# A change to a kernel

A Trainium2 kernel in raw Bass. Each change is traced through the code before it is run; then its result is given, and at the end why.

## The inputs

From the reference program:

~~~python
kernel_name = 'mk_flamingo_gated_d2_seqx_r8_715ac1'
~~~

The reference program's inputs, by name, type and shape:

~~~text
x: float32 [8, 128, 256]
ctx_2048: float32 [8, 128, 256]
g_xattn: float32 [2]
g_ffn: float32 [2]
L0_xattn_Wq: float32 [256, 256]
L0_xattn_bq: float32 [256]
L0_xattn_Wk: float32 [256, 256]
L0_xattn_bk: float32 [256]
L0_xattn_Wv: float32 [256, 256]
L0_xattn_bv: float32 [256]
L0_xattn_Wo: float32 [256, 256]
L0_xattn_bo: float32 [256]
L0_ffn_router_w: float32 [256, 8]
L0_ffn_gate_w: float32 [8, 256, 512]
L0_ffn_up_w: float32 [8, 256, 512]
L0_ffn_down_w: float32 [8, 512, 256]
L1_xattn_q_w: float32 [256, 256]
L1_xattn_q_b: float32 [256]
L1_xattn_k_w: float32 [256, 256]
L1_xattn_k_b: float32 [256]
L1_xattn_v_w: float32 [256, 256]
L1_xattn_v_b: float32 [256]
L1_xattn_k_img_w: float32 [256, 256]
L1_xattn_k_img_b: float32 [256]
L1_xattn_v_img_w: float32 [256, 256]
L1_xattn_v_img_b: float32 [256]
L1_xattn_o_w: float32 [256, 256]
L1_xattn_o_b: float32 [256]
L1_xattn_norm_q_w: float32 [256]
L1_xattn_norm_k_w: float32 [256]
L1_xattn_norm_k_img_w: float32 [256]
L1_ffn_ln1_w: float32 [256]
L1_ffn_ln2_w: float32 [256]
L1_ffn_wq: float32 [256, 2048]
L1_ffn_wk: float32 [256, 2048]
L1_ffn_wv: float32 [256, 2048]
L1_ffn_wo: float32 [2048, 256]
L1_ffn_gate_w: float32 [16, 256]
L1_ffn_eg_w: float32 [16, 176, 256]
L1_ffn_eu_w: float32 [16, 176, 256]
L1_ffn_ed_w: float32 [16, 256, 176]
L1_ffn_sg_w: float32 [352, 256]
L1_ffn_su_w: float32 [352, 256]
L1_ffn_sd_w: float32 [256, 352]
~~~

## The kernel

This version passes the check below. Parts that the changes do not touch are left out, as marked.

~~~python
from contextlib import ExitStack
import concourse.bass as bass
from concourse import mybir
F32 = mybir.dt.float32
F32R = mybir.dt.float32r
BF16 = mybir.dt.bfloat16
ALU = mybir.AluOpType
ACT = mybir.ActivationFunctionType
AX = mybir.AxisListType
B, S, D = 8, 128, 256
P = 128
T = B * S
C = D // P
XH, XD = 16, 16
AH, AD = 16, 128
# ... lines 16 to 22 left out
CTX = 4
# ... lines 24 to 40 left out
def after(eng, sem, n):
    if isinstance(n, int) and n <= 0:
        return
    eng.wait_ge(sem, n)
def build(nc, ctx_d, x_d, wx_d, vec_d, col_d, gate_d, rw0_d, rw1_d, moe0_d, moe1_d, attn_d, attnv_d, out_d):
    stack = ExitStack()
    with stack:
# ... lines 48 to 52 left out
        X = sb("X", [P, B, D])
# ... lines 54 to 89 left out
        class Xb:
            def __init__(m, n, where):
                def buf(name, *shape):
                    return sb(f"x{n}_{name}", [P, *shape], where=where)
# ... lines 94 to 100 left out
                m.mx, m.rden, m.cx = buf("mx", XH), buf("rden", XH), buf("cx", XH, XD)
# ... lines 102 to 149 left out
        araw = [sb(f"araw{i}", [P, 3 * D], where=l1) for i in range(2)]
        ah = [sb(f"ah{i}", [P, 3 * D], F32R, l1) for i in range(2)]
        al = [sb(f"al{i}", [P, 3 * D], F32R, l1) for i in range(2)]
        avraw = sb("avraw", [P, C, 2 * AD], where=l1)
        avh = sb("avh", [P, C, 2 * AD], F32R, l1)
        avl = sb("avl", [P, C, 2 * AD], F32R, l1)
# ... lines 156 to 176 left out
        qT_ = [sb(f"aqT{i}", [P, T], where=g) for i in range(2)]
        kT_ = [sb(f"akT{i}", [P, T], where=g) for i in range(2)]
# ... lines 179 to 202 left out
        dve_chain, pool_chain = sem("dve_chain"), sem("pool_chain")
        phase_end = sem("phase_end")
        class Xs:
            def __init__(s, n):
# ... lines 207 to 214 left out
                s.sub_done = sem(f"x{n}_sub_done")
# ... lines 216 to 269 left out
        aw_in = [sem("aw_in0"), sem("aw_in1")]
        av_in, av_split = sem("av_in"), sem("av_split")
        aw_split, ring_done, ring_act, ring_dve, ahi_done = (
            sem(k) for k in ("aw_split", "ring_done", "ring_act", "ring_dve", "ahi_done"))
        masked, aexp_done, norm_done, wo_done = (sem(k) for k in ("masked", "aexp_done", "norm_done", "wo_done"))
        block = stack.enter_context(nc.Block())
        def pool_wait(pool, sm_, n):
            after(pool, sm_, n)
            if not isinstance(n, int):
                pool.sem_inc(pool_turns, 1)
# ... lines 280 to 282 left out
        def fill(n, bank):
            for _ in range(n):
# ... lines 285 to 288 left out
            return nc.tensor.matmul(out, wl_, xh_, start=False, stop=last, **kw)
        def steps():
            return range(-3, B + 1)
        def has(b):
            return 0 <= b < B
        def first_turns(n):
            first = [("V", 0, "D")] if n == -1 else []
            early = [(name, 2, reader) for name, reader in (("K", "A"), ("V", "D")) if n == -1]
            late = [] if n == 0 else [("K", n + 2, "A")], [] if n in (-2, 0) else [("V", n + 2, "D")]
            def routed(*bs):
                return [("F", b, "A") for b in bs]
            last, end = n == B - 1, n == B
            return [*first, *(routed(0, 1) if last else []), ("cxT", n - 1, "A"), *((f"P{i}", n, "A") for i in range(4)),
                    *(routed(4) if end else []), ("O", n - 1, "D"), *late[0], ("oT", n, "A"), ("Q", n + 2, "A"), *late[1],
                    *(routed(2, 3) if last else []), ("cx", n, "D"), ("xT", n + 3, "A"), *early, *(routed(5, 6, 7) if end else [])]
        def second_turns(n):
            ins = {B - 4: [0], B - 3: [1], B - 2: [2], B - 1: [3]}.get(n, [])
            return [*([("Q2", 0, "D")] if n == -1 else []), ("Q", n + 2, "A"), ("cxT", n - 1, "A"), *((f"P{i}", n, "A") for i in range(4)),
                    ("xT", n + 3, "A"), *(("F", b, "D") for b in ins), ("O", n - 1, "D"), ("oT", n, "A"),
                    *([("Q2", n + 2, "D")] if n > -2 else []), ("cx", n, "D"),
                    *(("F", b, "D") for b in {B - 1: [4], B: [5, 6, 7]}.get(n, []))]
        def turns_of(L):
# ... lines 311 to 317 stand in the diff
            w, out = which * D, PS[:, si % 4, :]
            for c in cs:
                m = three(pe, out, ah[par][:, w + c * P:w + (c + 1) * P], al[par][:, w + c * P:w + (c + 1) * P],
                          tTh[:, c, half * HALF:(half + 1) * HALF], tTl[:, c, half * HALF:(half + 1) * HALF], c == 0, c == C - 1)
            if c == C - 1:
                m.then_inc(ring_done, 1)
        def value_product(pe, k, si, ts=range(2)):
            for t in ts:
                t0 = (2 * k + t) * S
                for c in range(C):
                    m = three(pe, PS[:, si % 4, t * 2 * AD:(t + 1) * 2 * AD], tTh[:, c, t0:t0 + S], tTl[:, c, t0:t0 + S],
                              avh[:, c, :], avl[:, c, :], c == 0, c == C - 1)
            if t == 1:
                m.then_inc(ring_done, 1)
        def router_product(b):
            for c in range(C):
                m = nc.tensor.matmul(PS[:, 2, b * E0:(b + 1) * E0], rT[:, c, b * S:(b + 1) * S], rw[:, c, 0:E0], start=(c == 0), stop=(c == C - 1))
            return m
        def xattn_pe(pe, L):
            s, m_ = xs[L], xbs[L]
            half_of = {"K": (0, 0), "VQ"[1 - L]: (0, D), "VQ"[L]: (1, 0), "O": (1, D)}
# ... lines 339 to 341 left out
            def read(name, b):
                reader = turns[L][turn_no[L][name, b]][2]
                pe.wait_ge(s.act_free if reader == "A" else s.dve_free, reads_no[L][name, b])
            def bank(name, b):
                k = turn_no[L][name, b]
                if k >= 4:
                    read(*turns[L][k - 4][:2])
                return turn_bank(L, name, b)
            def rows_to_columns(name, b, src):
                out = bank(name, b)
                for c in range(C):
                    m = nc.tensor.transpose(out[:, c * P:(c + 1) * P], src[:, c * P:(c + 1) * P], ident[:, :])
# ... lines 354 to 357 left out
            def columns(name, b, src):
                out = bank(name, b)
                for o in range(C):
                    for c in range(C):
                        m = nc.tensor.matmul(out[:, o * P:(o + 1) * P], weights(name, c, o * P, (o + 1) * P), src[:, c, :], start=(c == 0), stop=(c == C - 1))
                m.then_inc(s.turn_done, 1)
            def rows(name, b, src):
                out = bank(name, b)
                for c in range(C):
                    m = nc.tensor.matmul(out[:, 0:D], src[:, c, :], weights(name, c, 0, D), start=(c == 0), stop=(c == C - 1))
                m.then_inc(s.turn_done, 1)
            def keys(b):
                pe.wait_ge(s.ctx_in[b % CTX], 16 * (b // CTX + 1))
                if b == 0:
                    pe.wait_ge(wx_in[0][0], 16)
                columns("K", b, m_.cT[b % CTX])
# ... lines 374 to 382 left out
            def scores(b):
# ... lines 384 to 386 left out
                after(pe, s.sub_done, 2 * b)
# ... lines 388 to 400 left out
            def values(b):
                read("P3", b)
                if L == 0:
                    read("V", b)
                out = bank("oT", b)
                for h in range(XH):
                    r0, k = 32 * (h % 4), h // 4
                    v = m_.v17[:, b % 3, h, :] if L == 0 else V1[:, b, h, :]
                    place = 4 * (h % HT // 2) + 2 * (h // HT) + h % 2
                    m = nc.tensor.matmul(out[r0:r0 + XD + 1, k * S:(k + 1) * S], v, m_.probT[:, place, :], start=True, stop=True)
                m.then_inc(s.turn_done, 1)
            def values_back(b):
                read("oT", b)
                out = bank("cx", b)
# ... lines 415 to 417 left out
            def values_columns(b):
                read("cx", b)
                rows_to_columns("cxT", b, m_.cx[:, :, :].rearrange("p h d -> p (h d)"))
            def output(b):
                read("cxT", b)
                rows("O", b, m_.cxT)
# ... lines 424 to 438 left out
            if L == 0:
# ... lines 440 to 442 left out
                for n in steps():
# ... lines 444 to 462 left out
                    if has(n + 2) and n != 0:
                        keys(n + 2)
                    if has(n):
                        values(n)
# ... lines 467 to 475 left out
                    if last:
                        pe.wait_ge(late_in, 48)
                        pe.wait_ge(s.sub_done, 2 * B)
# ... lines 479 to 482 left out
                        router(3)
                        routed_turn(6)
                        for b in range(4, 7):
                            router(b)
                        routed_turn(7)
                    if has(n + 3):
                        normed(n + 3)
                    if n == -1:
                        keys(2)
                        rows("V", 2, m_.cT[2])
                return
            pe.wait_ge(Es.kv_free, 2 * B)
            pe.wait_ge(Es.kt_free, B)
            fill(4, 7)
            for n in steps():
                if has(n + 1):
                    scores(n + 1)
                if n == -1:
                    query_squares(0)
                if has(n + 2):
                    queries(n + 2)
# ... lines 504 to 511 stand in the diff
                if has(n + 3):
                    normed(n + 3)
                if B - 4 <= n < B:
                    input_turn(n - B + 4)
                if has(n - 1):
                    output(n - 1)
                if has(n):
                    values(n)
# ... lines 520 to 540 stand in the diff
            s, m_ = xs[L], xbs[L]
            def turn(name, b):
                act.wait_ge(s.turn_done, turn_no[L][name, b] + 1)
                return turn_bank(L, name, b)
            def copy(name, b, dst, n):
                nc.scalar.activation(dst, turn(name, b)[:, 0:n], ACT.Copy).then_inc(s.act_free, 1)
            def columns(name, b, dst):
                copy(name, b, dst[:, :, :].rearrange("p c s -> p (c s)"), D)
            def keys(b):
                k = turn("K", b)
                for c in range(C):
                    for odd in range(2):
                        m = nc.scalar.activation(m_.k2T[b % 2][:, c, odd, :], k[:, c * P:(c + 1) * P], ACT.Identity,
                                                 bias=masked_bk[:, c, odd:odd + 1], scale=pair_rows[:, odd:odd + 1])
                m.then_inc(s.act_free, 1)
            def queries(b):
                q = turn("Q", b)
                for c in range(C):
                    part = q[:, c * P:(c + 1) * P]
                    if L:
                        nc.scalar.activation(m_.sq[:, c, :], part, ACT.Square, bias=col("bq1", c))
                        m = nc.scalar.activation(m_.qT[b % 2][:, c, :], part, ACT.Identity, bias=scaled_bq[:, c:c + 1], scale=col("nq1", c))
# ... lines 563 to 565 left out
            def exps(b, g):
                act.wait_ge(s.sub_done, 2 * b + g + 1)
# ... lines 568 to 571 left out
            def pt(b, i):
                copy(f"P{i}", b, m_.probT[:, 4 * i:4 * i + 4, :].rearrange("p t s -> p (t s)"), 4 * S)
# ... lines 574 to 582 left out
            def value_rows_back(n):
                copy("oT", n, m_.oT[:, :, :].rearrange("p k s -> p (k s)"), 4 * S)
            def routed(b):
                nc.scalar.activation(rT[:, :, b * S:(b + 1) * S], turn("F", b)[:, 0:D].rearrange("p (c s) -> p c s", c=C), ACT.Copy).then_inc(s.act_free, 1)
            if L == 0:
                for n in steps():
# ... lines 589 to 600 left out
                    if n == -1:
                        keys(1)
# ... lines 603 to 605 left out
                    if has(n + 2) and n not in (-1, 0):
                        keys(n + 2)
# ... lines 608 to 614 left out
                    if n == -1:
                        columns("xT", 2, m_.xT)
                        keys(2)
# ... lines 618 to 644 left out
        def mean_square(src, tmp, dst):
            return nc.vector.tensor_tensor_reduce(out=tmp, in0=src, in1=src, scale=1.0 / D, scalar=RMS_EPS, op0=ALU.mult, op1=ALU.add, accum_out=dst)
# ... lines 647 to 653 left out
        def power(pool, norm, b0=0):
            use = [(n, a) for n, a, _ in POWERS].index((norm, b0))
# ... lines 656 to 658 left out
        def powered(dve, norm, b0=0):
            dve.wait_ge(rstd_done, 1 + [(n, a) for n, a, _ in POWERS].index((norm, b0)))
# ... lines 661 to 670 left out
        def input_rows(eng, b):
            eng.wait_ge(in_power_done, 1 + [b0 <= b < b1 for b0, b1 in INPUTS].index(True))
            eng_ = nc.gpsimd if b < MOST else nc.vector
            eng_.tensor_scalar(FX[:, b, :], X[:, b, :], mv[:, b, 0:1], in_rstd[:, b:b + 1], ALU.subtract, ALU.mult).then_inc(n_done if b < MOST else n_last, 1)
        def input_high(act, b):
            act.wait_ge(xs[1].turn_done, turn_no[1]["F", b] + 1)
# ... lines 677 to 679 left out
        def input_low(dve, b):
            dve.wait_ge(thi_done, b + 1)
            for c in range(C):
                m = nc.vector.scalar_tensor_tensor(out=tTl[:, c, b * S:(b + 1) * S], in0=turn_bank(1, "F", b)[:, c * P:(c + 1) * P], scalar=col("ln1", c),
                                                   in1=tTh[:, c, b * S:(b + 1) * S].bitcast(F32), op0=ALU.mult, op1=ALU.subtract)
# ... lines 685 to 690 left out
        def ln_scale(out, src, b, eng=None):
            return (eng or nc.vector).tensor_scalar(out, src, mv[:, b, 0:1], rstd[:, b:b + 1], ALU.subtract, ALU.mult)
        def xattn_dve(dve, L, ch, rest_of_rows=None):
            s, m_ = xs[L], xbs[L]
            def turn(name, b):
                dve.wait_ge(s.turn_done, turn_no[L][name, b] + 1)
                return turn_bank(L, name, b)
            def values(b):
                nc.vector.tensor_tensor(m_.v17[:, b % 3, :, 0:XD], turn("V", b)[:, 0:D].rearrange("p (h d) -> p h d", d=XD),
                                        vec("bv0").rearrange("p (h d) -> p h d", d=XD), ALU.add).then_inc(s.dve_free, 1)
            def softmax(b, g):
# ... lines 702 to 705 left out
                nc.vector.tensor_tensor(m_.prob[b % 2][:, 8 * g:8 * g + 8, :], sc, m8.unsqueeze(2).broadcast_to([P, 8, S]), ALU.subtract).then_inc(s.sub_done, 1)
            def normalise(b):
                o = turn("cx", b).rearrange("p (h d) -> p h d", d=32)
                ch.link(nc.vector.reciprocal(m_.rden[:, :].unsqueeze(2), o[:, :, XD:XD + 1]))
                nc.vector.tensor_tensor(m_.cx[:, :, :], o[:, :, 0:XD], m_.rden[:, :].unsqueeze(2).broadcast_to([P, XH, XD]), ALU.mult).then_inc(s.dve_free, 1)
            def query_mean(b):
                nc.vector.tensor_scalar(q_mean[:, b:b + 1], turn("Q2", b)[:, 0:1], XD / D, XD * RMS_EPS, ALU.mult, ALU.add).then_inc(s.dve_free, 1)
            def output(b):
                o = turn("O", b)
                dve.wait_ge(s.res_done, b + 1)
                nc.vector.scalar_tensor_tensor(out=X[:, b, :], in0=o[:, 0:D], scalar=tg[:, L:L + 1], in1=X[:, b, :], op0=ALU.mult, op1=ALU.add).then_inc(s.dve_free, 1)
                dve.wait_ge(s.dve_free, reads_no[L]["O", b])
                stats = nc.vector.bn_stats(st[:, b, :], X[:, b, :])
                if L and b + 1 in [b1 for _, b1 in INPUTS]:
                    ch.link(stats)
                    input_moments(ch, [b1 for _, b1 in INPUTS].index(b + 1))
                elif L == 0 and b in (EARLY - 1, MOST - 1, MOST, B - 1):
# ... lines 723 to 726 left out
            if L == 0:
                for n in steps():
                    if has(n + 1):
                        softmax(n + 1, 0)
                    if n == -1:
                        values(0)
# ... lines 733 to 736 left out
                    if has(n + 2) and n not in (-2, 0):
                        values(n + 2)
                    if n == -1:
                        values(2)
                    if n == B - 2:
                        output(n - 1)
                    if n == B - 1:
                        moments(ch, MOST, MOST + 1)
                    if has(n):
                        normalise(n)
                    if n + EARLY in range(EARLY, B):
                        rest_of_rows(n + EARLY)
                    if n == MOST - 1:
                        moments(ch, 0, EARLY)
                    if n == MOST:
                        moments(ch, EARLY, MOST)
                    if n == B - 1:
                        routed_row(MOST)
                moments(ch, MOST + 1, B)
                routed_row(B - 1)
                return
            for n in steps():
                if has(n + 1):
                    softmax(n + 1, 0)
                if n == -1:
                    query_mean(0)
                if has(n + 1):
                    softmax(n + 1, 1)
                if n == -1:
# ... lines 766 to 774 stand in the diff
                    input_low(dve, 5)
                    input_rows(dve, B - 1)
                    input_low(dve, 6)
# ... lines 778 to 784 stand in the diff
        def routing_constants():
            for e in range(E0):
                nc.gpsimd.memset(tile_starts[:, e:e + 1], float(e * P))
                if e:
                    nc.gpsimd.memset(upto[:, e, 0:e], float(P))
                nc.gpsimd.memset(upto[:, e, e:], 0.0)
            for j in range(SLOTS):
                nc.gpsimd.memset(tile_ids[:, j:j + 1], float(j))
            for e in range(E0):
                nc.gpsimd.memset(rank8[:, e:e + 1], float(E0 - e))
        def xattn_pool(pool, L):
            s, m_ = xs[L], xbs[L]
            def normed(b):
                if b >= 2:
                    pool.wait_ge(s.turn_done, turn_no[L]["xT", b - 2] + 1)
                powered(pool, *group(("ln1", "ln3")[L], b))
                ln_scale(m_.xn[b % 2][:, :], X[:, b, :], b, nc.gpsimd).then_inc(s.ln_done, 1)
            def residual(b):
                pool.wait_ge(s.bo_scaled, 1)
                pool.wait_ge(s.ln_done, b + 1)
                nc.gpsimd.tensor_tensor(X[:, b, :], X[:, b, :], vec(f"bo{L}"), ALU.add).then_inc(s.res_done, 1)
# ... lines 806 to 813 left out
            def queries(b):
                pool.wait_ge(s.dve_free, reads_no[L]["Q2", b])
# ... lines 816 to 823 left out
            if L:
                queries(0)
                queries(1)
            residual(0)
            for n in range(B):
                if not L and n + 3 in range(EARLY, B):
                    power(pool, "ln1", n + 3)
                if not L and n == 2:
                    routing_constants()
                if L and n == 1:
                    power(pool, "ln3", EARLY)
                if n + 3 < B:
                    normed(n + 3)
                if L and n + 2 < B:
                    masked_keys(n + 2)
                    queries(n + 2)
                if n + 1 < B:
                    residual(n + 1)
                if not L and n in (EARLY, MOST):
                    b0 = n // MOST * EARLY
                    power(pool, "ln2", b0)
# ... lines 845 to 850 stand in the diff
                    input_rows(pool, n - 3)
                if L and n == 5:
                    input_rows(pool, 2)
                    input_rows(pool, 3)
        def xattn_sp(sp):
            s = xs[0]
            def load(b):
                if b >= CTX:
                    sp.wait_ge(s.turn_done, turn_no[0]["V", b - CTX] + 1)
                sp.dma_start(xb0.cT[b % CTX][:, :, :], ctx_d[b]).then_inc(s.ctx_in[b % CTX], 16)
            def expert_weights(e):
                sp.dma_start(WE[:, e, :], moe0_d[e]).then_inc(Es.w_in, 16)
            def weights(i, half):
                sp.dma_start(WX[i][:, half, :, :], wx_d[i, half]).then_inc(wx_in[i][half], 16)
            def rows(part):
                b0, b1 = X_PARTS[part]
                sp.dma_start(X[:, b0:b1, :], x_d[b0:b1].rearrange("b s d -> s b d")).then_inc(x_in[part], 16)
            rows(0)
            sp.dma_start(cols[:, :, :].rearrange("p a c -> p (a c)"), col_d).then_inc(col_in, 16)
            load(0)
            weights(0, 0)
# ... lines 872 to 902 left out
        def is_shared(j):
            return isinstance(j, int) and j < SJ
        def acc(half, c):
            return PS[:, 4 + 2 * half + c, :]
        def is_last_tile(j):
            return isinstance(j, int) and j == J1 - 1
# ... lines 909 to 913 left out
        def moe_pe(pe):
# ... lines 915 to 960 left out
            def down(u, half, par, split):
                pe.wait_ge(s.w_split, split)
# ... lines 963 to 972 left out
            def down_in_rows(u, half, par, split):
                pe.wait_ge(s.w_split, split)
# ... lines 975 to 980 left out
            def tile(j, par, cnt):
                pe.wait_ge(s.w_split, 4 * j + 2)
                for half in range(2):
# ... lines 984 to 992 left out
                    elif half:
                        down(u - 1, 0, par, 4 * j + 4)
                    elif not is_first(j):
                        down(u - 1, 1, 1 - par, 4 * j)
                if isinstance(j, int) and j == SJ - 2:
# ... lines 998 to 1004 left out
        def moe_act(act):
# ... lines 1006 to 1016 left out
            def tile(j, par, cnt):
# ... lines 1018 to 1035 left out
                if isinstance(j, int) and j == SJ - 2:
# ... lines 1037 to 1040 left out
        def moe_dve(dve, ch):
# ... lines 1042 to 1059 left out
            def logits():
# ... lines 1061 to 1064 left out
                v.tensor_tensor(lg[:, :, :].rearrange("p (g k) e -> p g k e", k=2), scores, most.unsqueeze(3).broadcast_to([P, 4, 2, E1]), ALU.subtract).then_inc(s.lg_out, 1)
# ... lines 1066 to 1085 left out
            for half in range(2):
                dve.wait_ge(wo_done, AH + half)
                for k, c in enumerate((1, 0)):
# ... lines 1089 to 1102 left out
            for u, steps_ in enumerate(((logits,), (probabilities, largest), (chosen, weights), (), (), ())):
# ... lines 1104 to 1109 left out
        def moe_pool(pool):
            s = f1
            def split(j, par, a0, a1, k):
                nc.gpsimd.tensor_copy(wh[par][:, a0:a1], wraw[par][:, a0:a1]).then_inc(s.w_split, 1)
                pool_wait(pool, s.w_split, 4 * j + k + 1)
                nc.gpsimd.tensor_tensor(wl[par][:, a0:a1], wraw[par][:, a0:a1], wh[par][:, a0:a1].bitcast(F32), ALU.subtract).then_inc(s.w_split, 1)
            def tile(j, par, cnt):
                pool_wait(pool, s.w_in[par], 16 * cnt + 16)
                early = isinstance(j, int) and j < 2
                if not early:
                    pool_wait(pool, s.u_done, 2 * j - 2)
                split(j, par, 0, 2 * D, 0)
                if not early:
                    pool_wait(pool, s.d_done, 2 * j - 2)
                split(j, par, 2 * D, 3 * D, 2)
# ... lines 1125 to 1162 left out
        def is_last(j):
            return isinstance(j, int) and j == SLOTS - 1
        def is_first(j):
            return isinstance(j, int) and j == 0
        def is_second(j):
            return isinstance(j, int) and j == 1
        def tile_rows(d, j):
            return d.rearrange("(j p) n -> j p n", p=P)[bass.ds(j, 1), :, :].rearrange("a p n -> (a p) n")
        def ffn_pe(pe):
            s = Es
            pe.wait_ge(xs[0].act_free, reads_no[0]["F", B - 1])
            router_product(B - 1).then_inc(s.lg_done, 1)
            def keys_values(i):
                b = KEYS[i]
                after(pe, s.kv_free, 2 * i - 4 if i < MOST else 0)
                for c in range(C):
                    src = xb0.cT[b % CTX][:, c, :] if i < CTX else rT[:, c, b * S:(b + 1) * S]
                    m = nc.tensor.matmul(kv_bank(i), src, WX[1][:, 0, c, :], start=(c == 0), stop=(c == C - 1))
# ... lines 1181 to 1268 left out
        def low_weights(eng, e, mat, c, done):
            eng.tensor_tensor(wgl[mat][:, c, :], expert_columns(e, mat, c), wgh[mat][:, c, :].bitcast(F32), ALU.subtract).then_inc(done, 1)
# ... lines 1271 to 1436 left out
        def ffn_pool(pool):
# ... lines 1438 to 1444 left out
            def low_parts(j):
                e = pool.value_load(ex[0:1, bass.ds(j, 1)], min_val=0, max_val=E0 - 1)
                pool_wait(pool, s.w_high, 4 * j + 2)
                low_weights(nc.gpsimd, e, 0, 1, s.w_low[1])
                pool_wait(pool, s.w_high, 4 * j + 3)
# ... lines 1450 to 1471 left out
        def ffn_sp(sp):
# ... lines 1473 to 1478 left out
            def tile(j, par, i):
                if not is_first(j) and not (isinstance(j, int) and j + 2 >= SLOTS):
# ... lines 1481 to 1494 left out
        PRE_RING, PER_RING, PRE_RA, PRE_RD, PER_R = 8, 12, 6, 2, 6
        LOOPS = (AH - 4) // 4
        def attn_pe(pe):
            def proj(h, par, which, half, si):
                head_product(pe, h, par, which, half, si)
            def values(k, si):
                value_product(pe, k, si)
            def pairs(lhs, rhs, half, si):
# ... lines 1503 to 1505 left out
                m.then_inc(ring_done, 1)
            def turn(h, half, si):
# ... lines 1508 to 1510 left out
                m.then_inc(ring_done, 1)
            def wo(h, par, last=False):
                pe.wait_ge(aw_split, 4 * h + 4)
                for half in range(2):
                    for c in range(C):
                        w0 = 2 * D + c * P
                        m = three(pe, acc(half, c), ah[par][:, w0:w0 + P], al[par][:, w0:w0 + P],
# ... lines 1518 to 1520 left out
            def head(h, place, pair, first=False):
                si, par, n = PRE_RING, place % 2, 1 - place % 2
                a, d = PRE_RA + PER_R * h, PRE_RD + PER_R * h
                pe.wait_ge(ring_act, a)
                pe.wait_ge(ring_dve, d if first else d - 2)
                pairs(qT_[par], kT_[par], 0, si)
                pe.wait_ge(aw_split, 4 * h + 6)
                proj(h + 1, n, 0, 0, si + 1)
                pe.wait_ge(ring_dve, d if first else d - 1)
                pairs(qT_[par], kT_[par], 1, si + 2)
                pe.wait_ge(ring_dve, d)
                proj(h + 1, n, 0, 1, si + 3)
                if not first:
                    wo(h - 1, n)
                pe.wait_ge(ring_dve, d + 1)
                proj(h + 1, n, 1, 0, si + 4)
                pe.wait_ge(ring_act, a + 1)
                proj(h + 1, n, 1, 1, si + 5)
                pe.wait_ge(ring_dve, d + 2)
                turn(h, 0, si + 6)
                pe.wait_ge(ring_act, a + 2)
                turn(h, 1, si + 7)
                if pair is not None:
                    pe.wait_ge(av_split, 2 * pair + 2)
                    for u in range(2):
                        pe.wait_ge(ring_dve, d + 3 + u)
                        values(2 * par + u, si + 8 + u)
                for half in range(2):
                    pe.wait_ge(ring_act, a + 3 + half)
                    if pair is None:
                        pe.wait_ge(ring_dve, d + 3 + half)
                    pairs(v4[:, place, :], pT, half, si + (8 if pair is None else 10) + half)
# ... lines 1553 to 1556 left out
                        nc.tensor.matmul(acc(b // 4, c)[:, b % 4 * S:(b % 4 + 1) * S], Z[:, b, c * P:(c + 1) * P], ident[:, :], start=False, stop=True, skip_group_check=True)
            def last_head(h, par):
                si, a, d = PRE_RING - 2, PRE_RA + PER_R * h - 2, PRE_RD + PER_R * h
                pe.wait_ge(ring_act, a)
                pe.wait_ge(ring_dve, d - 2)
                pairs(qT_[par], kT_[par], 0, si)
                pairs(qT_[par], kT_[par], 1, si + 1)
                pe.wait_ge(ring_dve, d)
                wo(h - 1, 1 - par)
                residual(0, 2)
                turn(h, 0, si + 2)
                residual(2, 4)
                turn(h, 1, si + 3)
                for half in range(2):
                    pe.wait_ge(ring_dve, d + 1 + half)
                    pe.wait_ge(ring_act, a + 1 + half)
                    pairs(v4[:, h % 4, :], pT, half, si + 4 + half)
                residual(4, B)
                pe.wait_ge(ring_dve, d + 4)
                wo(h, par, True)
            pe.wait_ge(ring_act, 1)
            pe.wait_ge(xs[1].dve_free, reads_no[1]["F", B - 1])
# ... lines 1579 to 1586 stand in the diff
            pe.wait_ge(xs[1].act_free, sum(r == "A" for _, _, r in turns[1]))
            open_acc()
            head(0, 0, 1, True)
            with pe.Fori(0, LOOPS) as i:
                for k in range(1, 5):
                    head(4 * i + k, k % 4, 2 * i + k // 2 + 1)
            head(AH - 3, 1, AH // 2 - 1)
            head(AH - 2, 2, None)
            last_head(AH - 1, 1)
        def attn_act(act):
            def copy(dst, half, r, si, done):
                act.wait_ge(ring_done, r + 1)
                nc.scalar.activation(dst[:, half * HALF:(half + 1) * HALF], PS[:, si % 4, :], ACT.Copy).then_inc(done, 1)
            def exps(h, half):
                act.wait_ge(masked, 2 * h + half + 1)
                for t in range(4):
                    b = 4 * half + t
                    nc.scalar.activation(sm[:, b, :], sm[:, b, :], ACT.Exp, bias=nmx[:, b:b + 1], scale=AD ** -0.5,
                                         accum_out=sums[:, b:b + 1]).then_inc(aexp_done, 1)
            def values(k, place, r, si):
                act.wait_ge(ring_done, r + 1)
                nc.scalar.activation(v4[:, place:place + 2, 2 * k * S:(2 * k + 2) * S].rearrange("p s (t d) -> p s t d", d=AD),
                                     PS[:, si % 4, :].rearrange("p (t s d) -> p s t d", s=2, d=AD), ACT.Copy).then_inc(ring_act, 1)
            def head(h, place, last=False, makes_values=True):
                par, n, late = place % 2, 1 - place % 2, 2 if last else 0
                r, si = PRE_RING + h * PER_RING - late, PRE_RING - late
                at, vt = (2, 4) if last else (6, 10 if makes_values else 8)
                for half in range(2):
                    exps(h, half)
                    if not last:
                        copy(qT_[n], half, r + 1 + 2 * half, si + 1 + 2 * half, ring_act)
                for half in range(2):
                    copy(pT, half, r + at + half, si + at + half, ring_act)
                if makes_values:
                    for u in range(2):
                        values(2 * par + u, (place // 2 * 2 + 2) % 4, r + 8 + u, si + 8 + u)
# ... lines 1623 to 1636 stand in the diff
                    head(4 * i + k, k % 4)
            head(AH - 3, 1)
            head(AH - 2, 2, makes_values=False)
            head(AH - 1, 3, True, False)
        def attn_dve(dve, ch):
            v = nc.vector
            def keys(dst, half, r, si):
                dve.wait_ge(ring_done, r + 1)
                v.tensor_copy(dst[:, half * HALF:(half + 1) * HALF], PS[:, si % 4, :]).then_inc(ring_dve, 1)
            def low_part(h, half, si):
                dve.wait_ge(ahi_done, 2 * h + half + 1)
                cols = slice(half * HALF, (half + 1) * HALF)
                split_lo(oTl[:, cols], PS[:, si % 4, :], oTh[:, cols]).then_inc(ring_dve, 1)
            def mask(h, half, r, si, d):
                dve.wait_ge(ring_done, r + 1)
                part = sm[:, 4 * half:4 * half + 4, :]
                v.tensor_tensor(part, PS[:, si % 4, :].rearrange("p (t s) -> p t s", s=S),
                                causal[:, :].unsqueeze(1).broadcast_to([P, 4, S]), ALU.add).then_inc(ring_dve, 1)
                dve.wait_ge(ring_dve, d + 1)
                m4 = nmx[:, 4 * half:4 * half + 4]
                ch.link(v.tensor_reduce(m4, part, AX.X, ALU.max))
                v.tensor_scalar(m4, m4, -(AD ** -0.5), None, ALU.mult).then_inc(masked, 1)
            def norm(h, half):
                dve.wait_ge(aexp_done, 8 * h + 4 * half + 4)
                part = sm[:, 4 * half:4 * half + 4, :]
                r4 = rsum[:, 4 * half:4 * half + 4]
                ch.link(v.reciprocal(r4, sums[:, 4 * half:4 * half + 4]))
                v.tensor_tensor(part, part, r4.unsqueeze(2).broadcast_to([P, 4, S]), ALU.mult).then_inc(norm_done, 1)
            def head(h, par, last=False, with_values=True):
                n, late = 1 - par, 2 if last else 0
                r, si, d = PRE_RING + h * PER_RING - late, PRE_RING - late, PRE_RD + PER_R * h
                step, vt = (1, 4) if last else (2, 10 if with_values else 8)
                for half in range(2):
                    mask(h, half, r + step * half, si + step * half, d + half)
                for half in range(2):
                    norm(h, half)
                if not last:
                    for half in range(2):
                        keys(kT_[n], half, r + 4 + half, si + 4 + half)
# ... lines 1676 to 1682 stand in the diff
            with dve.Fori(0, LOOPS) as i:
                ch.base, ch.n = start + i * steps, 0
                for k in range(1, 5):
                    head(4 * i + k, k % 2)
            ch.leave(start, steps, LOOPS)
# ... lines 1688 to 1718 stand in the diff
            input_power(pool, 3)
            input_power(pool, 4)
            power(pool, "ln4")
            pool.wait_ge(xs[1].dve_free, reads_no[1]["O", B - 1])
            nc.gpsimd.memset(causal[:, :], 0.0).then_inc(const_done, 1)
            pool.wait_ge(const_done, 4)
            nc.gpsimd.affine_select(out=causal[:, :], in_=causal[:, :], compare_op=ALU.is_ge, fill=NEG, base=0,
                                    pattern=[[-1, S]], channel_multiplier=1).then_inc(const_done, 1)
            head(1, 1, 0, True, 1)
            powered(pool, "ln4")
            for b in range(B):
                ln_scale(Z[:, b, :], X[:, b, :], b, nc.gpsimd).then_inc(z_done, 1)
            with pool.Fori(1, AH // 2 - 1) as i:
                head(2 * i, 0, i)
                head(2 * i + 1, 1, i, pair=i + 1)
            head(AH - 2, 0, AH // 2 - 1)
            head(AH - 1, 1, AH // 2 - 1)
        def attn_sp(sp):
            def load(par, src):
                sp.dma_start(araw[par][:, :], src).then_inc(aw_in[par], 16)
            def load_values(m):
                after(sp, av_split, 2 * m)
                sp.dma_start(avraw[:, :, :].rearrange("p c n -> p (c n)"), attnv_d[bass.ds(m, 1), :, :].rearrange("a p n -> (a p) n")).then_inc(av_in, 16)
            def load_heads(i):
                for par in range(2):
                    sp.wait_ge(aw_split, 4 * (2 * i + par) - 4)
# ... lines 1745 to 1755 left out
        def _(sp):
# ... lines 1757 to 1766 left out
        def _(pool):
# ... lines 1768 to 1790 left out
        def _(act):
# ... lines 1792 to 1801 left out
        def _(pe):
# ... lines 1803 to 1810 left out
        def _(dve):
# ... lines 1812 to 1908 left out
~~~

## The check

Each version is built for the chip and then run in the instruction-level simulator with its race detector on. The run must end, and the outputs must be finite and agree with the reference within bounds. A version can fail by a data race, a semaphore race, a deadlock, NaN or inf, wrong values, a read of memory that it has not written, or a refusal by the build. The simulator fills memory that was never written with NaN and refuses most reads of bytes that still belong to an earlier tile. The race detector takes semaphore waits and drains, with what follows from them, as order. Queue order serves between TensorE's matmuls and transposes, except in the row-tile case below; on another engine it does not order a compute instruction's write after an earlier compute instruction's read, whatever the distance. It also counts as data races, when nothing orders them, two engines on one PSUM bank and 32-partition quadrant, reads included; two matmuls from different row tiles of one tiling mode into one bank and quadrant; and two Pool instructions in which different Q7 cores both read or both write the same 16 partitions, the cores being counted from each operand's start partition. A wait on an engine's compute instruction covers its earlier compute instructions. Most reads of SBUF or PSUM bytes last written under another tensor's name are refused, padding included.

## Change 1, to the kernel above

~~~diff
--- before.py
+++ after.py
@@ -311,7 +311,10 @@
             return [turn for n in steps() for turn in (first_turns, second_turns)[L](n) if has(turn[1])]
         turns = [turns_of(L) for L in range(2)]
         turn_no = [{(name, b): k for k, (name, b, _) in enumerate(order)} for order in turns]
-        reads_no = [{(name, b): sum(r == reader for _, _, r in order[:k + 1]) for k, (name, b, reader) in enumerate(order)} for order in turns]
+        reads = [list(order) for order in turns]
+        early_norm = reads[1].pop(turn_no[1]["cx", B - 2])
+        reads[1].insert(turn_no[1]["O", B - 3], early_norm)
+        reads_no = [{(name, b): sum(r == reader for _, _, r in order[:k + 1]) for k, (name, b, reader) in enumerate(order)} for order in reads]
         def turn_bank(L, name, b):
             return PS[:, 4 + turn_no[L][name, b] % 4, :]
         def head_product(pe, h, par, which, half, si, cs=range(C)):
@@ -504,8 +507,7 @@
                 if has(n - 1):
                     values_columns(n - 1)
                 if n == B:
-                    pe.wait_ge(av_split, 2)
-                    value_product(pe, 0, 2, (0,))
+                    head_product(pe, 0, 0, 1, 0, 1, (0,))
                 if has(n):
                     for i in range(4):
                         pt(n, i)
@@ -520,21 +522,25 @@
                 if has(n + 2) and n > -2:
                     query_squares(n + 2)
                 if n == B - 1:
-                    pe.wait_ge(s.sub_done, 2 * B)
                     pe.wait_ge(aw_split, 2)
                     read("F", 3)
                     head_product(pe, 0, 0, 0, 0, 0, (0,))
                 if has(n):
                     values_back(n)
+                if n == B - 2:
+                    pe.wait_ge(s.sub_done, 2 * B)
+                    pe.wait_ge(av_split, 2)
+                    value_product(pe, 0, 2)
                 if n == B - 1:
                     head_product(pe, 0, 0, 0, 0, 0, (1,))
                     input_turn(4)
-            value_product(pe, 0, 2, (1,))
             input_turn(5)
-            head_product(pe, 0, 0, 1, 0, 1)
+            head_product(pe, 0, 0, 1, 0, 1, (1,))
             input_turn(6)
             value_product(pe, 1, 3)
             input_turn(7)
+            pe.wait_ge(ring_act, 2)
+            value_product(pe, 2, 2)
         def split_lo(lo, src, hi):
             return nc.vector.tensor_tensor(lo, src, hi.bitcast(F32), ALU.subtract)
         def xattn_act(act, L):
@@ -766,9 +772,12 @@
                     rest_of_rows()
                 if B - 4 <= n < B:
                     input_low(dve, n - B + 4)
+                if n == B - 2:
+                    normalise(n)
                 if has(n - 1):
                     output(n - 1)
                 if n == B - 1:
+                    normalise(n)
                     input_rows(dve, MOST)
                 if n == B:
                     nc.vector.tensor_scalar(ms[:, :].unsqueeze(2), mv[:, :, 1:2], LN_EPS, None, ALU.add).then_inc(stats_done, 1)
@@ -778,7 +787,7 @@
                     input_low(dve, 7)
                 if has(n + 2) and n > -2:
                     query_mean(n + 2)
-                if has(n):
+                if has(n) and n < B - 2:
                     normalise(n)
                 if n == B - 1:
                     input_low(dve, 4)
@@ -845,6 +854,13 @@
                     for b in range(b0, n):
                         powered(pool, "ln2", b0)
                         ln_scale(FX[:, b, :], X[:, b, :], b, nc.gpsimd).then_inc(Es.n_done, 1)
+                if L and n == 1:
+                    value_weights(pool, 0)
+                if L and n == 2:
+                    pool.wait_ge(aw_in[0], 16)
+                    head_split(pool, 0, 0, 0, 0, 2 * D, 0)
+                if L and n == 4:
+                    head_split(pool, 0, 0, 2 * D, 2 * D, D, 2)
                 if L and n in (3, 5):
                     input_power(pool, n // 2 - 1)
                 if L and n in (3, 4):
@@ -1579,8 +1595,6 @@
             proj(0, 0, 0, 1, 4)
             pe.wait_ge(ring_dve, 1)
             proj(0, 0, 1, 1, 5)
-            pe.wait_ge(ring_act, 2)
-            values(2, 6)
             pe.wait_ge(ring_act, 3)
             values(3, 7)
             pe.wait_ge(xs[1].dve_free, sum(r == "D" for _, _, r in turns[1]))
@@ -1623,14 +1637,14 @@
                 for half in range(2):
                     copy(oTh, half, r + vt + half, si + vt + half, ahi_done)
             act.wait_ge(xs[1].dve_free, reads_no[1]["O", B - 1])
-            copy(qT_[0], 0, 0, 0, ring_act)
+            copy(qT_[0], 0, 1, 0, ring_act)
+            values(0, 0, 0, 2)
             input_high(act, MOST)
             input_high(act, B - 1)
-            for k in range(2):
-                values(k, 0, (1, 3)[k], 2 + k)
-            copy(qT_[0], 1, 4, 4, ring_act)
-            for k in range(2, 4):
-                values(k, 0, 4 + k, 4 + k)
+            values(1, 0, 3, 3)
+            values(2, 0, 4, 6)
+            copy(qT_[0], 1, 5, 4, ring_act)
+            values(3, 0, 7, 7)
             head(0, 0)
             with act.Fori(0, LOOPS) as i:
                 for k in range(1, 5):
@@ -1676,7 +1690,7 @@
                 for half in range(2):
                     low_part(h, half, si + vt + half)
             keys(kT_[0], 0, 2, 1)
-            keys(kT_[0], 1, 5, 5)
+            keys(kT_[0], 1, 6, 5)
             dve.wait_ge(const_done, 5)
             head(0, 0)
             start, steps = ch.base + ch.n, 16
@@ -1688,31 +1702,30 @@
             head(AH - 3, 1)
             head(AH - 2, 0, with_values=False)
             head(AH - 1, 1, True)
+        def head_split(pool, h, par, dst, src, n, k):
+            nc.gpsimd.tensor_copy(ah[par][:, dst:dst + n], araw[par][:, src:src + n]).then_inc(aw_split, 1)
+            pool_wait(pool, aw_split, 4 * h + k + 1)
+            nc.gpsimd.tensor_tensor(al[par][:, dst:dst + n], araw[par][:, src:src + n], ah[par][:, dst:dst + n].bitcast(F32), ALU.subtract).then_inc(aw_split, 1)
+        def value_weights(pool, m):
+            pool_wait(pool, av_in, 16 * m + 16)
+            if isinstance(m, int) and m == 1:
+                pool_wait(pool, ring_done, PRE_RING)
+            elif not (isinstance(m, int) and m == 0):
+                pool_wait(pool, ring_done, PRE_RING + (2 * m - 3) * PER_RING + 10)
+            nc.gpsimd.tensor_copy(avh[:, :, :], avraw[:, :, :]).then_inc(av_split, 1)
+            pool_wait(pool, av_split, 2 * m + 1)
+            nc.gpsimd.tensor_tensor(avl[:, :, :], avraw[:, :, :], avh[:, :, :].bitcast(F32), ALU.subtract).then_inc(av_split, 1)
         def attn_pool(pool):
-            def split(h, par, dst, src, n, k):
-                nc.gpsimd.tensor_copy(ah[par][:, dst:dst + n], araw[par][:, src:src + n]).then_inc(aw_split, 1)
-                pool_wait(pool, aw_split, 4 * h + k + 1)
-                nc.gpsimd.tensor_tensor(al[par][:, dst:dst + n], araw[par][:, src:src + n], ah[par][:, dst:dst + n].bitcast(F32), ALU.subtract).then_inc(aw_split, 1)
-            def value_weights(m):
-                pool_wait(pool, av_in, 16 * m + 16)
-                if isinstance(m, int) and m == 1:
-                    pool_wait(pool, ring_done, PRE_RING)
-                elif not (isinstance(m, int) and m == 0):
-                    pool_wait(pool, ring_done, PRE_RING + (2 * m - 3) * PER_RING + 10)
-                nc.gpsimd.tensor_copy(avh[:, :, :], avraw[:, :, :]).then_inc(av_split, 1)
-                pool_wait(pool, av_split, 2 * m + 1)
-                nc.gpsimd.tensor_tensor(avl[:, :, :], avraw[:, :, :], avh[:, :, :].bitcast(F32), ALU.subtract).then_inc(av_split, 1)
             def head(h, par, cnt, first=False, pair=None):
                 pool_wait(pool, aw_in[par], 16 * cnt + 16)
                 if not first:
                     pool_wait(pool, ring_done, PRE_RING + (h - 2) * PER_RING - 4)
-                split(h, par, 0, 0, 2 * D, 0)
+                head_split(pool, h, par, 0, 0, 2 * D, 0)
                 if pair is not None:
-                    value_weights(pair)
+                    value_weights(pool, pair)
                 if not first:
                     pool_wait(pool, wo_done, h - 1)
-                split(h, par, 2 * D, 2 * D, D, 2)
-            head(0, 0, 0, True, 0)
+                head_split(pool, h, par, 2 * D, 2 * D, D, 2)
             input_power(pool, 2)
             input_rows(pool, 4)
             input_rows(pool, 5)
~~~

### Trace

1. Hunks in order.
- `reads_no`: for layer 1, `cx,6` is counted just before `O,5`.
- PE n=8: `value_product(pe, 0, 2, (0,))` and its `av_split` wait become `head_product(pe, 0, 0, 1, 0, 1, (0,))`, bank 1.
- PE n=6: after `values_back`, waits on `sub_done` 16 and `av_split` 2, then all of `value_product(pe, 0, 2)`, bank 2. n=7 loses its `sub_done` wait. The tail finishes keys half 0 and adds `value_product(pe, 2, 2)` after `ring_act` 2.
- DVE: `normalise(6)` moves before `output(5)`, and `normalise(7)` directly after `output(6)`.
- Pool: value weights at n=1, head 0 splits at n=2 and n=4. `attn_pool` loses `head(0, ...)`.
- `attn_pe` loses `ring_act` 2 and `values(2, 6)`.
- ACT and DVE get new ring numbers, and ACT `values(0)` moves before two `input_high` calls.
- Split helpers become functions of `build`.

2. Turn order, with k = `cxT,5`: P0..P3,6 are k+1..k+4, F2 k+5, O5 k+6, oT6 k+7, cx6 k+8, cxT6 k+9, P,7 k+10..k+13, F3 k+14, O6 k+15, oT7 k+16, cx7 k+17, F4 k+18, cxT7 k+19, O7 k+20, F5 k+21, F6 k+22, F7 k+23. The DVE code at n=6 runs `input_low(2)`, `normalise(6)`, `output(5)`, giving increments F2, cx6, O5. The pop index k+8 lies beyond the insert index k+6, so the list becomes F2, cx6, O5. At n=7 the code gives F3, O6, cx7, F4, the unmodified order. Counts agree, including `dve.wait_ge(s.dve_free, reads_no[L]["O", b])`.

3. Does `normalise(6)` before `output(5)` form a cycle? It needs cx6 from PE. `values_back(6)` reads oT6 (ACT), and its bank needs turn k+4, P3,6 (ACT). It does not need O5 read. Only P0,7 at k+10 needs O5, and PE reaches that after issuing cx6. `output(5)` then finds its turn already done. No cycle.

4. `m_.cx` and `m_.rden` are single buffers. Does `normalise(6)` overwrite `cx` under the cxT5 transposes? Its `turn("cx", 6)` wait demands k+9 completions, and cxT5 is an earlier PE turn, so that read has ended. For `rden`, DVE queue order does not order a write after an earlier read. The path is: the product of `normalise(5)` increments `dve_free`, `read("cx", 5)` on PE waits on it before cxT5, then cx6 follows, then the DVE wait. Both are ordered. `normalise(7)` has the same path through cxT6.

5. `value_product(pe, 0, 2)` at n=6 reads `tTh`/`tTl` for b=0,1 without an F wait. Is that ordered? `sub_done` 16 comes from `softmax(7, 1)` on DVE at n=6. `input_low(0)` ran at DVE n=4 and `input_low(1)` at n=5, both earlier on that engine, and each waits `thi_done`, which brings in the ACT high half. A wait on an engine's compute instruction covers its earlier compute instructions. `scores(7)` is issued at the start of PE n=6, so `sub_done` can reach 16. The same wait frees banks 0 to 3 from the softmax reads, provided score banks lie there, as turns use 4 to 7.

6. Ring numbers as PE completes them: r0 values(0) bank 2, r1 queries half 0 bank 0, r2 keys half 0 bank 1, r3 values(1) bank 3, r4 values(2) bank 2, r5 queries half 1 bank 0, r6 keys half 1 bank 1, r7 values(3) bank 3. ACT waits: `copy(qT_[0], 0, 1, 0)` ≥2; `values(0, 0, 0, 2)` ≥1; `values(1, 0, 3, 3)` ≥4; `values(2, 0, 4, 6)` ≥5, bank 6%4=2; `copy(..., 5, 4)` ≥6; `values(3, 0, 7, 7)` ≥8. DVE: `keys(kT_[0], 0, 2, 1)` ≥3 and `keys(kT_[0], 1, 6, 5)` ≥7. Every reader names its own product. Totals remain 8, 6 and 2, matching `PRE_RING`, `PRE_RA` and `PRE_RD`.

7. Bank reuse. ACT increments `ring_act`: q0=1, v0=2, v1=3, v2=4, q1=5, v3=6. values(2) overwrites bank 2 after `ring_act` 2, which is v0. Queries half 1 needs 1; values(3) overwrites bank 3 after 3, which is v1. Keys half 1 follows `ring_dve` 1. Head 0 waits `ring_act` 6. The deleted `ring_act` 2 wait moved with its product.

8. `value_product(pe, 2, 2)` reads b=4,5, and now precedes `attn_pe`'s wait on the F7 read. Who orders `input_low(5)`? The turn waits are insufficient: F6 needs F4 read (k+18), and F7 needs only cxT7 (k+19). `ring_act` 2 says nothing about `input_low(5)` either. But `input_turn(7)` transposes row 7, which `input_rows(dve, B - 1)` writes, incrementing `n_last`. DVE executes `input_low(dve, 5)` immediately before that instruction. The PE wait on `n_last` for row 7 therefore covers the low parts of 4 and 5, and through `thi_done` the high parts. The body of `input_turn` is left out; the row's only writer is DVE, so the `n_last` wait is its natural form. The suspicion closes on that basis.

9. Could PE stop at `ring_act` 2? ACT first waits for `dve_free` at O7, then `ring_done` 2 and 1, all produced before `input_turn(7)` is needed. DVE reaches O7 from PE's n=8 output. ACT's v0 precedes `input_high(MOST)`, which needs F6, already issued. No loop.

10. Accumulation: bank 0 stays open between c=0 and c=1 across cx7, a bank 4..7 turn. Bank 1 stays open across O7 and F5, also elsewhere. `first_mm` clears only its own bank, as the Trainium skill's PSUM page says, so neither partial sum is disturbed. Keys c=0 at n=8 reads b=0..3, covered by `read("F", 3)` and `aw_split` 2 at n=7.

11. Pool order: `av_split` 1,2 at n=1; `aw_split` 1,2 at n=2; 3,4 at n=4, with inner waits `k+1` = 1 and 3. Head 1 then waits 5 and 7. `wo(0)` needs 4 and `load_heads` needs 4 for head 2, unchanged. `head_split` with `2 * D, 2 * D, D` fits width 3D. Inputs are gated by `av_in` 16 and `aw_in[0]` 16. `load_values(0)` has no wait; the start of `attn_sp`, and where it is called, are left out. An SP wait on late layer-1 progress would deadlock Pool at n=1, but no printed line shows one.

12. Overlays: `avh`, `ah` lie at `l1`, whose base is left out. By Pool n=1, `normed(4)` has waited for layer 1's xT2 and Pool has waited on Q2 reads, so PE, ACT and DVE are past the expert phase. ACT `values(0)` now writes `v4` before F7; it follows the wait for O7, and `v4`'s place is left out. Neither gives a printed conflict.

13. Names: `head_split` and `value_weights` are bound in `build` before the engine bodies are called, since those stand last. The waits are integers, so `pool_turns` is not incremented.

14. Weighing: counts, banks and ring numbers agree. The riskiest new access is `value_product(pe, 2, 2)` on row 5, closed by `input_rows(dve, B - 1)` standing after `input_low(dve, 5)`. What remains is unseen placement and SP waits. The forecast is a pass.

Verdict before the run: it passes the check (chance of passing: 82 in 100).

### Result

The version passed the check. It also gave the right result on a Trainium2 chip.

## Why change 1 passed

A near version failed with a data race:

~~~text
RaceCondition: Single-core race (core 0)
READ(X) without proper synchronization with prior op WRITE(X) which is DVE instruction #374, but this READ is only synchronized with DVE instructions through #373.
Prior Instruction I-6693 : DVE TensorScalarPtr wait:S[x1_res_done]>=6 out=[dt.float32@X_set+1280:[[2048, 128], [1, 256]]] in=[dt.float32@PS_set+3072:[[4096, 128], [1, 256]], dt.float32@tg_set+1:[[4, 128], [1, 1]], dt.float32@X_set+1280:[[2048, 128], [1, 256]]] op0=AluOpType.mult reverse0=False op1=AluOpType.add reverse1=False apply_transpose=False is_tensor_scalar_addr=False is_scalar_tensor_tensor=True is_tensor_tensor_scan=False negate_second_output=False  update:S[x1_dve_free]++1
[cut]
~~~

From that version to this one:

~~~diff
--- before.py
+++ after.py
@@ -312,5 +312,8 @@
         turns = [turns_of(L) for L in range(2)]
         turn_no = [{(name, b): k for k, (name, b, _) in enumerate(order)} for order in turns]
-        reads_no = [{(name, b): sum(r == reader for _, _, r in order[:k + 1]) for k, (name, b, reader) in enumerate(order)} for order in turns]
+        reads = [list(order) for order in turns]
+        early_norm = reads[1].pop(turn_no[1]["cx", B - 2])
+        reads[1].insert(turn_no[1]["O", B - 3], early_norm)
+        reads_no = [{(name, b): sum(r == reader for _, _, r in order[:k + 1]) for k, (name, b, reader) in enumerate(order)} for order in reads]
         def turn_bank(L, name, b):
             return PS[:, 4 + turn_no[L][name, b] % 4, :]
@@ -768,8 +771,8 @@
                 if n == -1:
                     rest_of_rows()
+                if B - 4 <= n < B:
+                    input_low(dve, n - B + 4)
                 if n == B - 2:
                     normalise(n)
-                if B - 4 <= n < B:
-                    input_low(dve, n - B + 4)
                 if has(n - 1):
                     output(n - 1)
~~~

The easiest thing to break was the agreement between DVE's order of `dve_free` increments and `reads_no`. At n=6 DVE runs `input_low` for row 2, `normalise(6)`, then `output(5)`: F2, cx6, O5. The turn order has F2, O5, oT6, cx6. `reads[1].insert(turn_no[1]["O", B - 3], early_norm)` puts cx6 before O5, so `dve.wait_ge(s.dve_free, reads_no[L]["O", b])` waits for O5's own increment.

The near version ran cx6, F2, O5 with the old counts. If O5 is counted as N there, its write is really increment N+1, while F2 already supplies N. The wait before `bn_stats` could therefore pass before the write to `X[:, 5, :]` finished. The message fits: the write is at `X_set+1280` (5 × 256) with `tg_set+1` (layer 1), and the read of X is covered only through #373, one short of #374. The reader is cut off and is likely that `bn_stats`.

The second hunk makes DVE's order agree with the edited list: with cx6 ahead of F2, the count for F2 would be met by cx6's increment. Whether that alone would fail was not run, and no printed wait shows it: F2's bank is next taken by cxT6, and `values_columns` first does `read("cx", b)`, whose count would cover both increments. That the DRAIN does not make a same-engine read after a write safe, and that the semaphore removes the stale read, is on the Trainium skill's VectorE page.

The trace in hindsight. The forecast was right. Step 2 decided it: it listed DVE's increments as "F2, cx6, O5", matched them with the edited list, and named the very `dve_free` wait that the near version broke. It did not spell out the race that a short count gives. Several steps rested on left-out lines: 5 (score banks), 8 (the `n_last` wait in `input_turn`), 11 (the start of `attn_sp`) and 12 (placement of `avh`, `ah`, `v4`). The simulator pass settles these doubts for the checker: no race, stale read or deadlock. The chip run separately gave the right result.

To carry over. When work on an engine is reordered and its readers wait on counts from a table, recount every increment in the new issue order against that table, including the engine's wait on its own write.
